# A change to a kernel

A Trainium2 kernel in raw Bass. Each change is traced through the code before it is run; then its result is given, and at the end why.

## The inputs

The reference program's inputs, by name, type and shape:

~~~text
x: float32 [64, 32, 256]
ctx_1024: float32 [64, 257, 256]
mask_Bx1xSxS2_bf0: bool [64, 1, 32, 257]
L0_xattn_q_w: float32 [256, 256]
L0_xattn_q_b: float32 [256]
L0_xattn_k_w: float32 [256, 256]
L0_xattn_k_b: float32 [256]
L0_xattn_v_w: float32 [256, 256]
L0_xattn_v_b: float32 [256]
L0_xattn_o_w: float32 [256, 256]
L0_xattn_o_b: float32 [256]
L0_attn_Wq: float32 [256, 256]
L0_attn_bq: float32 [256]
L0_attn_Wk: float32 [256, 256]
L0_attn_bk: float32 [256]
L0_attn_Wv: float32 [256, 256]
L0_attn_bv: float32 [256]
L0_attn_Wo: float32 [256, 256]
L0_attn_bo: float32 [256]
L0_ffn_weight: float8_e4m3fn [256, 256]
L0_ffn_weight_scale: float32 []
L0_ffn_bias: float32 [256]
L1_xattn_w_q: float32 [256, 256]
L1_xattn_b_q: float32 [256]
L1_xattn_w_k: float32 [256, 256]
L1_xattn_b_k: float32 [256]
L1_xattn_w_v: float32 [256, 256]
L1_xattn_b_v: float32 [256]
L1_xattn_w_o: float32 [256, 256]
L1_xattn_b_o: float32 [256]
L1_attn_gate_w1: float32 [256, 64]
L1_attn_gate_b1: float32 [64]
L1_attn_gate_w2: float32 [64, 32]
L1_attn_gate_b2: float32 [32]
L1_attn_U_w: float32 [256, 32]
L1_attn_V_w: float32 [256, 32]
L1_attn_conv_w: float32 [256, 3]
L1_attn_out_w: float32 [32, 256]
L1_attn_out_b: float32 [256]
L1_ffn_router_w: float32 [256, 8]
L1_ffn_router_b: float32 [8]
L1_ffn_sw1: float32 [256, 512]
L1_ffn_sb1: float32 [512]
L1_ffn_sw2: float32 [512, 256]
L1_ffn_sb2: float32 [256]
L1_ffn_rw1: float32 [8, 256, 512]
L1_ffn_rb1: float32 [8, 512]
L1_ffn_rw2: float32 [8, 512, 256]
L1_ffn_rb2: float32 [8, 256]
~~~

## The kernel

This version passes the check below. Parts that the changes do not touch are left out, as marked.

~~~python
from contextlib import ExitStack
import numpy as np
import concourse.bass as bass
from concourse import mybir
F32 = mybir.dt.float32
F32R = mybir.dt.float32r
BF16 = mybir.dt.bfloat16
I32 = mybir.dt.int32
U8 = mybir.dt.uint8
FP8 = mybir.dt.float8e4
ALU = mybir.AluOpType
ACT = mybir.ActivationFunctionType
AX = mybir.AxisListType
B, S, D = 64, 32, 256
SK = 257
SP = SK + SK % 2
P = 128
NT = B * S // P
# ... lines 19 to 23 left out
LAST = 32
KC = D // P
U = 4
# ... lines 27 to 36 left out
def build(nc, a):
    with ExitStack() as ctx:
        def sb(name, shape, dt=F32):
            return ctx.enter_context(nc.sbuf_tensor(name, shape, dt))
        def sem(name):
            return ctx.enter_context(nc.semaphore(name))
# ... lines 43 to 45 left out
        class Scratch(ExitStack):
            def __call__(self, name, shape, dt=F32):
                return self.enter_context(nc.sbuf_tensor(name, shape, dt))
        psum = ctx.enter_context(nc.psum_tensor("psum", [P, 8, 512], F32))
        x = sb("x", [P, NT, D])
        ln_rstd = sb("ln_rstd", [P, NT])
        ident = sb("ident", [P, P])
        eps = sb("eps", [P, 1])
        bn_out = sb("bn_out", [P, NT, 6])
        x_loaded = [sem(f"x_loaded{i}") for i in range(NT // U)]
        consts_loaded = sem("consts_loaded")
        consts_cast = sem("consts_cast")
        tables_loaded = sem("tables_loaded")
        x_tiles = a["x"].rearrange("(t p) c -> p t c", p=P)
        out_tiles = a["out"].rearrange("(t p) c -> p t c", p=P)
        x_stats = sem("x_stats")
        chain = sem("chain")
        chained = [0]
        passed = {}
        def hold(eng, semaphore, count):
            if eng not in passed:
                passed[eng] = sem(f"passed_{len(passed)}")
            eng.wait_ge(semaphore, count)
            eng.sem_inc(passed[eng], 1)
# ... lines 70 to 74 left out
        ln_ready, ln_step = sem("ln_ready"), sem("ln_step")
# ... lines 76 to 80 left out
        def group_ready(eng, layer, g):
            eng.wait_ge(ln_ready, layers.index(layer) * (NT // U) + g + 1)
        def pool_rstd(pool, stats, count, g):
            def done(*ins):
                for i in ins:
                    i.then_inc(ln_step, 1)
                ln_steps[0] += len(ins)
                pool.wait_ge(ln_step, ln_steps[0])
            own = slice(g * U, (g + 1) * U)
            rstd, shift = ln_rstd[:, own], ln_shift[:, own]
            diff, both, spread, var, root, power = (ln_work[:, n, :] for n in range(6))
            pool.wait_ge(stats, count)
            if ln_groups[0] > 0:
                pool.wait_ge(ln_ready, ln_groups[0])
            ln_groups[0] += 1
            done(nc.gpsimd.tensor_tensor(diff, bn_out[:, own, 1], bn_out[:, own, 4], ALU.subtract),
                 nc.gpsimd.tensor_tensor(spread, bn_out[:, own, 2], bn_out[:, own, 5], ALU.add),
                 nc.gpsimd.tensor_tensor(both, bn_out[:, own, 1], bn_out[:, own, 4], ALU.add))
            done(nc.gpsimd.tensor_tensor(diff, diff, diff, ALU.mult),
                 nc.gpsimd.tensor_scalar(spread, spread, 4.0 / D, 4.0 * EPS, ALU.mult, ALU.add),
                 nc.gpsimd.tensor_scalar(both, both, -0.5, None, ALU.mult))
            done(nc.gpsimd.tensor_tensor(var, spread, diff, ALU.add))
            done(nc.gpsimd.tensor_tensor(root, var, ln_power[:], ALU.pow))
            done(nc.gpsimd.tensor_tensor(power, root, root, ALU.mult))
            done(nc.gpsimd.tensor_tensor(power, power, var, ALU.mult))
            done(nc.gpsimd.tensor_scalar(power, power, -1.0, 3.0, ALU.mult, ALU.add))
            done(nc.gpsimd.tensor_tensor(rstd, root, power, ALU.mult))
            nc.gpsimd.tensor_tensor(shift, both, rstd, ALU.mult).then_inc(ln_ready, 1)
        class Small:
            def __init__(self, name, cross):
                self.name, self.cross = name, cross
        sm_xn = sb("sm_xn", [P, U, D])
        rope_cos = sb("rope_cos", [P, DH])
        rope_sin = sb("rope_sin", [P, DH])
        ident_b = sb("ident_b", [P, P], BF16)
        bias_rows = sb("bias_rows", [P, 1])
        bias_pick = sb("bias_pick", [P, P], BF16)
# ... lines 118 to 124 stand in the diff
        for name, cross in (("xattn0", True), ("attn0", False)):
            c = Small(name, cross)
# ... lines 127 to 132 stand in the diff
        sm_zeroed = sem("small_zeroed")
        XT, V, QK, SC, O, OUT = 0, 1, 2, 4, 6, 7
        def bank(u, k):
            return psum[:, 2 * u + k, :]
        def steps(depth, step):
            for s in range(len(smalls) * NT + depth):
                step(lambda d: (s - d, (s - d) % U), lambda d: 0 <= s - d < len(smalls) * NT)
        def layer(t):
# ... lines 141 to 146 stand in the diff
                for k in range(KC):
                    mm = nc.tensor.matmul(psum[:, OUT, 0:D], c.b_v[:, k, :], c.w_o[:, k, :], start=(k == 0), stop=(k == KC - 1))
                mm.then_inc(c.bias_product, 1)
            def step(n, live):
                if live(0):
# ... lines 152 to 158 stand in the diff
                if live(3):
                    t, u = n(3)
                    pe.wait_ge(sm["pT_ready"], t + 1)
                    pe.wait_ge(sm["v_ready"], t + 1)
                    if t > 0:
                        pe.wait_ge(sm["o_ready"], t)
                    for h in range(H):
                        for b in range(BT):
                            mm = nc.tensor.matmul(psum[strip(b), O, h * DO:(h + 1) * DO], sm_pT[strip(b), u, h * S:(h + 1) * S],
                                                  sm_v[strip(b), u, h, :], start=True, stop=True, skip_group_check=True)
                    mm.then_inc(sm["pv_done"], 1)
                if live(4):
# ... lines 171 to 174 left out
                    if t == U:
                        bias_product(smalls[1])
                    if t in (0, U):
                        pe.wait_ge(smalls[t // U].bias_ready, 1)
                    for k in range(KC):
                        mm = nc.tensor.transpose(psum[:, OUT, k * P:(k + 1) * P], sm_o[:, u, k * P:(k + 1) * P], ident[:])
                    mm.then_inc(sm["oT_done"], 1)
# ... lines 182 to 198 stand in the diff
                        pe.wait_ge(sm["bias_split"], 6 * smalls.index(c) + 6)
                    nc.tensor.matmul(psum[:, QK + t % 2, :], bias_pick[:], c.b_parts[:], start=False, stop=True,
                                     skip_group_check=True).then_inc(sm["qk_done"], 1)
# ... lines 202 to 213 stand in the diff
                if live(1):
                    t, u = n(1)
                    pe.wait_ge(sm["qT_ready"], t + 1)
                    pe.wait_ge(sm["kT_ready"], t + 1)
                    if t > 1:
                        pe.wait_ge(sm["shifted"], t - 1)
                    nc.tensor.matmul(psum[:, SC + t % 2, :], ident_b[:], causal_b[:].unsqueeze(1).broadcast_to([P, H, S]),
                                     start=True, stop=False, skip_group_check=True)
# ... lines 222 to 242 stand in the diff
                    if t >= U:
                        act.wait_ge(sm["xT_done"], t - U + 1)
                    if u == 0:
                        group_ready(act, layer(t).name, t % NT // U)
                    r = t % NT
                    nc.scalar.activation(sm_xn[:, u, :], x[:, r, :], ACT.Identity, bias=ln_shift[:, r:r + 1],
                                         scale=ln_rstd[:, r:r + 1]).then_inc(sm["norm_ready"], 1)
# ... lines 250 to 259 stand in the diff
                    if t >= U:
                        act.wait_ge(sm["pv_done"], t - U + 1)
                    nc.scalar.activation(sm_v[:, u, :, 0:DH], psum[:, V, 0:D].rearrange("p (h d) -> p h d", d=DH),
                                         ACT.Copy).then_inc(sm["v_ready"], 1)
# ... lines 264 to 277 stand in the diff
                                         ACT.Copy).then_inc(x1["last_high"], 1)
                if n(0)[0] == len(smalls) * NT + 1:
                    ffn_normalise(act, 0)
            steps(4, step)
        def small_vector(dve):
            def bias(c):
                dve.wait_ge(c.bias_product, 1)
                dve.wait_ge(c.weights_loaded, 16 * 3)
                nc.vector.tensor_tensor(c.b_o[:], psum[:, OUT, 0:D], c.b_o[:], ALU.add).then_inc(c.bias_ready, 1)
            dve.wait_ge(sm_zeroed, 2)
            heads = lambda v: v.rearrange("p (h d) -> p h d", d=DH)
            def step(n, live):
                if live(4):
                    t, u = n(4)
                    dve.wait_ge(sm["rinv_ready"], t + 1)
                    if t >= U:
# ... lines 294 to 299 stand in the diff
                    dve.wait_ge(sm["x_biased"], t + 1)
                    r = t % NT
                    nc.vector.tensor_tensor(x[:, r, :], psum[:, OUT, D:2 * D], x[:, r, :], ALU.add).then_inc(sm["x_updated"], 1)
                    if t == U - 1:
                        bias(smalls[1])
                if live(6):
                    t, u = n(6)
                    row_stats(dve, t % NT, sm["x_updated"], t + 1, sm["stats_ready"])
# ... lines 308 to 334 stand in the diff
                    nc.vector.tensor_tensor(sm_p[:, u, :].rearrange("p (h s) -> p h s", s=S),
                                            psum[:, SC + t % 2, :].rearrange("p (h s) -> p h s", s=S),
                                            sm_max[:, u, :].unsqueeze(2).broadcast_to([P, H, S]), ALU.subtract).then_inc(sm["shifted"], 1)
                if live(0) and n(0)[0] == NT - 1:
                    ffn_weights(dve)
# ... lines 340 to 345 stand in the diff
                    half = [P, 2 * H, DH // 2]
                    nc.vector.tensor_tensor(sn[:, :, 0:8], qk[:, :, 8:16], rope_sin[:, 0:8].unsqueeze(1).broadcast_to(half),
                                            ALU.mult).then_inc(sm["rope_parts"], 1)
                    nc.vector.tensor_tensor(sn[:, :, 8:16], qk[:, :, 0:8], rope_sin[:, 8:16].unsqueeze(1).broadcast_to(half),
                                            ALU.mult).then_inc(sm["rope_parts"], 1)
                    nc.vector.tensor_tensor(cs, qk, rope_cos[:].unsqueeze(1).broadcast_to([P, 2 * H, DH]),
                                            ALU.mult).then_inc(sm["rope_parts"], 1)
                if live(0):
                    t, u = n(0)
                    pair = lambda v: v.rearrange("p (i r d) -> p i r d", r=2, d=DH)
                    dve.wait_ge(sm["rope_parts"], 3 * (t + 1))
                    nc.vector.tensor_tensor(sm_k[:, t % 2, :, 0:4:3, :], pair(sm_cosd[:, t % 2, 1, :]), pair(sm_sind[:, t % 2, 1, :]),
# ... lines 358 to 363 stand in the diff
                    if t >= U:
                        dve.wait_ge(sm["pv_done"], t - U + 1)
                    nc.vector.transpose(sm_pT[:, u, :], sm_p[:, u, :]).then_inc(sm["pT_ready"], 1)
                if n(0)[0] == len(smalls) * NT + 2:
                    ffn_scales(dve, 0)
                if n(0)[0] == len(smalls) * NT + 3:
# ... lines 370 to 374 left out
        def pool_bias(pool, norm_ready, x_biased, bias_ready, b_o):
            pool.wait_ge(bias_ready, 1)
            with pool.Fori(0, NT) as t:
                pool.wait_ge(norm_ready, t + 1)
                nc.gpsimd.tensor_tensor(x[:, t, :], x[:, t, :], b_o, ALU.add).then_inc(x_biased, 1)
        def small_bias(eng, c):
            def split(ins):
                ins.then_inc(sm["bias_split"], 1)
                split.count += 1
                eng.wait_ge(sm["bias_split"], split.count)
            split.count = 6 * smalls.index(c)
            low = slice(2 * S, P)
            eng.wait_ge(c.qk_bias_loaded, 16)
            split(eng.tensor_copy(c.b_parts[:], c.b_qk[:]))
            split(eng.tensor_tensor(c.b_qk[:], c.b_qk[:], c.b_parts[:], ALU.subtract))
            split(eng.tensor_copy(c.b_parts[S:2 * S, :], c.b_qk[S:2 * S, :]))
            split(eng.tensor_copy(c.b_parts[low, :], c.b_qk[low, :]))
# ... lines 392 to 406 stand in the diff
                nc.gpsimd.tensor_tensor(x[:, r, :], x[:, r, :], c.b_o[:], ALU.add).then_inc(sm["x_biased"], 1)
                if t == 8:
                    small_bias(nc.gpsimd, smalls[1])
                if t >= 10 and t % U == 2 and (t - 10) // U < NT // U + 2:
                    g = (t - 10) // U
                    pool_rstd(pool, sm["stats_ready"], U * (g + 1), g % (NT // U))
                if t == 20:
                    x1_pool_weights(pool)
                if t == 23:
                    pool.wait_ge(x1["last_high"], 1)
                    nc.gpsimd.tensor_tensor(x1_cls[1][:], x1_cl[:], x1_cls[0][:].bitcast(F32), ALU.subtract).then_inc(x1["last_split"], 1)
# ... lines 418 to 422 left out
        f8 = {s: sem(f"ffn0_{s}") for s in (
            "weights_loaded", "w_ready", "norm_ready", "amax_ready", "scale_ready", "inv_ready", "scaled", "exponent_ready",
            "magic_ready", "added", "q_ready", "total_ready", "qT_done", "qT_ready", "out_done", "x_biased", "x_updated",
# ... lines 426 to 429 left out
        def ffn_weights(dve):
            dve.wait_ge(f8["weights_loaded"], 16 * 3)
# ... lines 432 to 438 left out
        def ffn_scales(dve, i):
            for u in range(U):
                dve.wait_ge(f8["norm_ready"], U * i + u + 1)
# ... lines 442 to 459 left out
        def ffn_outputs(dve, i):
            dve.wait_ge(f8["total_ready"], i + 1)
            for u in range(U):
                t = U * i + u
                dve.wait_ge(f8["out_done"], U * i + 2 * (u // 2 + 1))
# ... lines 465 to 469 left out
        def ffn_vector(dve):
            dve.wait_ge(x1["weights_loaded"], 16 * 9)
            dve.wait_ge(x1["bias_product"], 1)
            nc.vector.tensor_tensor(x1_bo[:], psum[:, 6, 0:D], x1_bo[:], ALU.add).then_inc(x1["bias_ready"], 1)
            for i in range(ROUNDS):
# ... lines 475 to 479 left out
                for u in range(U):
                    dve.wait_ge(f8["added"], U * i + u + 1)
                    nc.vector.tensor_tensor(f8_q[:, u, :], f8_xn[:, i % 2, u, :], f8_magic[:, u, :], ALU.subtract).then_inc(f8["q_ready"], 1)
            x1_context(dve, 0, 0)
            ffn_outputs(dve, ROUNDS - 1)
        def ffn_pool(pool):
            pool.wait_ge(f8["w_ready"], 1)
            pool_rstd(pool, sm["stats_ready"], NT + 3 * U, 2)
            for i in range(ROUNDS):
# ... lines 489 to 494 left out
                for u in range(U):
                    t = U * i + u
                    pool.wait_ge(f8["norm_ready"], t + 1)
# ... lines 498 to 502 left out
        def ffn_tensor(pe, i):
            pe.wait_ge(f8["w_ready"], 1)
            for v in range(PAIRS):
                pe.wait_ge(f8["q_ready"], U * i + 2 * v + 2)
                if i > 0:
                    pe.wait_ge(f8["qT_ready"], U * (i - 1) + 2 * v + 2)
# ... lines 509 to 513 left out
            for v in range(PAIRS):
                pe.wait_ge(f8["qT_ready"], U * i + 2 * v + 2)
                if i > 0:
                    pe.wait_ge(f8["x_updated"], U * (i - 1) + 2 * v + 2)
                for u in range(2 * v, 2 * v + 2):
                    for k in range(KC):
                        mm = nc.tensor.matmul(fed(u), f8_qT[:, u, k, :], f8_w[:, k, :], start=(k == 0), stop=(k == KC - 1),
                                              skip_group_check=True)
                mm.then_inc(f8["out_done"], 2)
        def ffn_normalise(act, i):
            group_ready(act, "ffn0", i)
            for u in range(U):
                t = U * i + u
                nc.scalar.activation(f8_xn[:, i % 2, u, :], x[:, t, :], ACT.Identity, bias=ln_shift[:, t:t + 1],
                                     scale=ln_rstd[:, t:t + 1]).then_inc(f8["norm_ready"], 1)
        def ffn_scalar(act):
# ... lines 530 to 537 left out
            for i in range(ROUNDS):
                if i + 1 < ROUNDS:
                    scale(i + 1)
                for v in range(PAIRS):
                    act.wait_ge(f8["qT_done"], U * i + 2 * v + 2)
                    if i > 0:
                        act.wait_ge(f8["out_done"], U * (i - 1) + 2 * v + 2)
                    nc.scalar.activation(f8_qT[:, 2 * v:2 * v + 2, :, :].rearrange("p u k s -> p (u k s)"),
                                         psum[:, v, :].bitcast(BF16)[:, 0:2 * D], ACT.Copy).then_inc(f8["qT_ready"], 2)
# ... lines 547 to 576 left out
        x1 = {s: sem(f"xattn1_{s}") for s in (
# ... lines 578 to 583 left out
        def x1_bias_product(pe):
            pe.wait_ge(x1["weights_loaded"], 16 * 9)
            pe.wait_ge(sm["o_ready"], len(smalls) * NT)
            for k in range(KC):
                mm = nc.tensor.matmul(psum[:, 6, 0:D], x1_bv[:, k, :], x1_wo[:, k, :], start=(k == 0), stop=(k == KC - 1))
            mm.then_inc(x1["bias_product"], 1)
        def vl_bank(g):
            return psum[:, 4 + g // 2, g % 2 * D:(g % 2 + 1) * D]
        def x1_last_values(pe):
            pe.wait_ge(x1["last_split"], 1)
            pe.wait_ge(x1["w_split"], 4)
# ... lines 595 to 599 left out
        def x1_last_scalar(act):
            for v in range(PAIRS):
                act.wait_ge(x1["vl_done"], 2 * (v + 1))
                nc.scalar.activation(x1_vl[:, 2 * v:2 * v + 2, :].rearrange("p g c -> p (g c)"), psum[:, 4 + v, :],
                                     ACT.Copy).then_inc(x1["vl_ready"], 2)
        def queries_tensor(pe, i):
            if i == 0:
                pe.wait_ge(x1["vl_ready"], NT // U)
            for v in range(PAIRS):
                pe.wait_ge(x1["norm_ready"], U * i + 2 * v + 2)
                if i > 0:
                    pe.wait_ge(x1["xT_ready"], PAIRS * (i - 1) + v + 1)
# ... lines 612 to 615 left out
                mm.then_inc(x1["xT_done"], 1)
            pe.wait_ge(x1["xT_ready"], PAIRS * (i + 1))
# ... lines 618 to 626 left out
        def queries_normalise(act, i):
            group_ready(act, "xattn1", i)
            if i > 0:
                act.wait_ge(x1["xT_done"], PAIRS * i)
            for u in range(U):
                t = U * i + u
                nc.scalar.activation(x1_xn[:, u, :], x[:, t, :], ACT.Identity, bias=ln_shift[:, t:t + 1],
                                     scale=ln_rstd[:, t:t + 1]).then_inc(x1["norm_ready"], 1)
        def queries_scalar(act, i):
            if i > 0:
                act.wait_ge(x1["q_done"], KC * i)
            for v in range(PAIRS):
                act.wait_ge(x1["xT_done"], PAIRS * i + v + 1)
# ... lines 640 to 645 left out
        def context_high(act, t, par, k):
            act.wait_ge(x1["ctx_loaded"], 16 * (t + 1))
            nc.scalar.activation(x1_cs[par][0][:, k, :], x1_ctx[:, k, :], ACT.Copy).then_inc(x1["ctx_high"], 1)
# ... lines 649 to 682 left out
        def exact(out, pairs, first, last, **kw):
            for n, (v, w) in enumerate(pairs):
                mm = nc.tensor.matmul(out, v, w, start=(first and n == 0), stop=(last and n == len(pairs) - 1), **kw)
            return mm
        def parts(v, w):
            return ((v[0], w[0]), (v[0], w[1]), (v[1], w[0]))
# ... lines 689 to 695 left out
        def x1_piece(pe, n, t, par, there):
# ... lines 697 to 717 left out
            elif kind == "plT":
                low = LAST * ((t - 1) % U)
# ... lines 720 to 900 left out
                nc.gpsimd.tensor_copy(high[:], w[:]).then_inc(x1["w_split"], 1)
                pool.wait_ge(x1["w_split"], 1 if w is x1_wk else 3)
                nc.gpsimd.tensor_tensor(low[:], w[:], high[:].bitcast(F32), ALU.subtract).then_inc(x1["w_split"], 1)
        def x1_context(eng, t, par):
            high, low = x1_cs[par]
# ... lines 906 to 1007 left out
        def mix_tensor(pe):
            pe.wait_ge(mx["weights_loaded"], 16 * 7)
            pe.wait_ge(mx["one_ready"], 2)
            for i in range(ROUNDS):
# ... lines 1012 to 1035 left out
                for v in range(PAIRS):
                    for n in range(2):
                        u = 2 * v + n
                        mm = nc.tensor.matmul(mixed(v)[:, n * D:(n + 1) * D], mx_glob[:, u * P:(u + 1) * P], mx_wo[:], start=False, stop=True,
                                              skip_group_check=True)
# ... lines 1041 to 1047 left out
        def mix_scalar(act):
            nc.scalar.preload_act_table(ACT.Sigmoid)
            act.wait_ge(mx["weights_loaded"], 16 * 7)
            def take(i):
                if i > 1:
                    act.wait_ge(mx["y_ready"], KC * (i - 1))
                for v in range(PAIRS):
                    act.wait_ge(mx["xT_done"], U * i + 2 * v + 2)
                    source = turned(v).rearrange("p (u k s) -> p k u s", u=2, k=KC)
                    own = slice(v * 2 * P, (v + 1) * 2 * P)
# ... lines 1058 to 1217 left out
        def moe_list(dve):
# ... lines 1219 to 1226 left out
            nc.vector.tensor_scalar(me_token[:], me_goal[:], B * S - 1, None, ALU.bitwise_and).then_inc(me["list_ready"], 1)
# ... lines 1228 to 1294 left out
        def tokens_place(act):
            ready(act, "high_ready", 1)
            nc.scalar.activation(me_place[:, :, 0], me_at, ACT.Copy, scale=me_row1[:, 0:1]).then_inc(me["place_ready"], 1)
# ... lines 1298 to 1321 left out
        def slot_tensor(pe):
# ... lines 1323 to 1335 left out
            for i in range(SLOTS + 1):
# ... lines 1337 to 1356 left out
                own = e
                if i + 1 < SLOTS:
                    e = expert_of(pe, i + 1)
        def slot_scalar(act):
            def turn(i):
# ... lines 1362 to 1364 left out
                nc.scalar.activation(me_sT[:, i % 2].rearrange("p k s -> p (k s)"), psum[:, 4 + i % 2, 0:D], ACT.Copy).then_inc(me["sT_ready"], 1)
# ... lines 1366 to 1424 left out
        def moe_sync(sp):
# ... lines 1426 to 1429 left out
            for dst, src in ((me_keep, "keep"), (me_one, "one"), (me_first, "first"), (me_count, "count"), (me_lane, "lane"),
                             (me_tile, "tile"), (me_spare, "spare"), (me_row1, "row1"), (me_again, "again")):
                sp.dma_start(dst[:], a[f"moe1_{src}"]).then_inc(me["weights_loaded"], 16)
# ... lines 1433 to 1437 left out
            for gr in range(NG):
                ready(sp, "norm_ready", TG * (gr + 1))
# ... lines 1440 to 1454 left out
        with Scratch() as scratch:
            f8_xn = scratch("f8_xn", [P, 2, U, D])
            f8_magic = scratch("f8_magic", [P, U, D])
            f8_q = scratch("f8_q", [P, U, D], BF16)
            f8_qT = scratch("f8_qT", [P, U, KC, P], BF16)
            f8_amax = scratch("f8_amax", [P, U])
# ... lines 1461 to 1492 stand in the diff
            x1_s = scratch("x1_s", [P, G, SK])
            x1_xT = scratch("x1_xT", [P, KC, U * P])
            x1_qT = scratch("x1_qT", [P, KC, NT * P])
            x1_mask = [scratch(f"x1_mask{n}", [P, BT, SK], BF16) for n in range(2)]
            x1_cs = [[scratch(f"x1_ctx{par}{n}", [P, KC, BT * SP], F32R) for n in ("h", "l")] for par in range(2)]
            x1_qs = scratch("x1_qs", [P, 2, KC, BT, 2 * S])
# ... lines 1499 to 1508 left out
        with Scratch() as scratch:
# ... lines 1510 to 1516 left out
        with Scratch() as scratch:
# ... lines 1518 to 1573 left out
        def _(sp):
            def x_group(i):
                sp.dma_start(x[:, U * i:U * (i + 1), :], x_tiles[:, U * i:U * (i + 1), :]).then_inc(x_loaded[i], 16)
            def small_weights(c):
                for w, dst in (("w_o", c.w_o), ("b_v", c.b_v), ("b_o", c.b_o)):
                    sp.dma_start(dst[:], a[f"{c.name}_{w}"]).then_inc(c.weights_loaded, 16)
            def context(c, u):
                sp.dma_start(sm_cT[:, u], a["ctx32"][u]).then_inc(c.ctx_loaded[u], 16)
            first, second = smalls
            x_group(0)
            sp.dma_start(first.w_qkv[:], a[f"{first.name}_w_qkv"]).then_inc(first.qkv_loaded, 16)
# ... lines 1585 to 1592 left out
            sp.dma_start(second.w_qkv[:], a[f"{second.name}_w_qkv"]).then_inc(second.qkv_loaded, 16)
# ... lines 1594 to 1596 left out
            sp.dma_start(f8_bits[:], a["ffn0_w"]).then_inc(f8["weights_loaded"], 16)
            sp.dma_start(f8_ws[:], a["ffn0_ws"]).then_inc(f8["weights_loaded"], 16)
            sp.dma_start(f8_bias[:], a["ffn0_bias"]).then_inc(f8["weights_loaded"], 16)
            c = small["xattn0"]
            for t in range(U, NT):
                sp.wait_ge(sm["v_done"], t - U + 1)
                sp.dma_start(sm_cT[:, t % U], a["ctx32"][t]).then_inc(c.ctx_loaded[t % U], 16)
            for dst, src in ((x1_wq, "wq"), (x1_wk, "wk"), (x1_wv, "wv"), (x1_wo, "wo"), (x1_bq, "bq"), (x1_bk, "bk"),
                             (x1_bv, "bv"), (x1_bo, "bo"), (x1_cl, "cl")):
                sp.dma_start(dst[:], a[f"xattn1_{src}"]).then_inc(x1["weights_loaded"], 16)
            for dst, src in ((mx_w[:], "w"), (mx_b1[:], "b1"), (mx_w2[:], "w2"), (mx_b2[on_u, :], "b2"), (mx_conv[:], "conv"),
                             (mx_wo[:], "wo"), (mx_keep[on_v, :], "keep")):
                sp.dma_start(dst, a[f"mix1_{src}"]).then_inc(mx["weights_loaded"], 16)
            for dst, src in ((me_ws, "ws"), (me_b1, "b1"), (me_b2, "b2"), (me_rw, "rw"), (me_rb, "rb")):
                sp.dma_start(dst[:], a[f"moe1_{src}"]).then_inc(me["weights_loaded"], 16)
            sp.dma_start(x1_ctx[:], a["ctx"][0]).then_inc(x1["ctx_loaded"], 16)
            sp.dma_start(x1_mask8[:], a["mask"][0]).then_inc(x1["mask_loaded"], 16)
            with sp.Fori(1, NT) as t:
                hold(sp, x1["ctx_split"], t)
                sp.dma_start(x1_ctx[:], a["ctx"][t]).then_inc(x1["ctx_loaded"], 16)
# ... lines 1617 to 1620 left out
        def _(pe):
            pe.wait_ge(consts_loaded, 16 * 5)
# ... lines 1623 to 1637 left out
        def _(act):
            act.dma_start(smalls[0].b_qk[:], a[f"{smalls[0].name}_b_qk"]).then_inc(smalls[0].qk_bias_loaded, 16)
            for dst, src in ((ident, "ident"), (bias_rows, "bias_rows"), (causal, "causal"), (rope_cos, "rope_cos"),
                             (rope_sin, "rope_sin")):
                act.dma_start(dst[:], a[src]).then_inc(consts_loaded, 16)
# ... lines 1643 to 1659 left out
        def _(dve):
            for i in range(NT // U):
                dve.wait_ge(x_loaded[i], 16)
                for t in range(U * i, U * (i + 1)):
# ... lines 1664 to 1669 stand in the diff
            x1_vector(dve)
            mix_vector(dve)
            moe_gates(dve)
            moe_slots(dve)
# ... lines 1674 to 1679 left out
        def _(pool):
# ... lines 1681 to 1684 left out
            nc.gpsimd.memset(sm_k[:], 0.0).then_inc(sm_zeroed, 1)
# ... lines 1686 to 1691 left out
def layout(inputs):
# ... lines 1693 to 1695 left out
    wide = lambda v: np.ascontiguousarray(np.broadcast_to(v.reshape(1, -1), (P, v.size)))
# ... lines 1697 to 1786 left out
~~~

## The check

Each version is built for the chip and then run in the instruction-level simulator with its race detector on. The run must end, and the outputs must be finite and agree with the reference within bounds. A version can fail by a data race, a semaphore race, a deadlock, NaN or inf, wrong values, a read of memory that it has not written, or a refusal by the build. The simulator fills memory that was never written with NaN and refuses most reads of bytes that still belong to an earlier tile. The race detector takes semaphore waits and drains, with what follows from them, as order. Queue order serves between TensorE's matmuls and transposes, except in the row-tile case below; on another engine it does not order a compute instruction's write after an earlier compute instruction's read, whatever the distance. It also counts as data races, when nothing orders them, two engines on one PSUM bank and 32-partition quadrant, reads included; two matmuls from different row tiles of one tiling mode into one bank and quadrant; and two Pool instructions in which different Q7 cores both read or both write the same 16 partitions, the cores being counted from each operand's start partition. A wait on an engine's compute instruction covers its earlier compute instructions. Most reads of SBUF or PSUM bytes last written under another tensor's name are refused, padding included.

## Change 1, to the kernel above

~~~diff
--- before.py
+++ after.py
@@ -118,7 +118,7 @@
         causal = sb("causal", [P, S])
         causal_b = sb("causal_b", [P, S], BF16)
         sm = {s: sem(f"small_{s}") for s in (
-            "bias_split", "norm_ready", "xT_done", "xT_ready", "qk_done", "v_done", "v_ready", "rope_parts", "q_roped", "k_roped",
+            "bias_split", "norm_ready", "xT_done", "xT_ready", "xT_split", "cT_high", "cT_split", "oT_split", "qk_done", "v_done", "v_ready", "rope_parts", "q_roped", "k_roped",
             "qT_ready", "kT_ready", "scores_done", "max_ready", "shifted", "exp_ready", "pT_ready", "pv_done", "rinv_ready",
             "o_ready", "oT_done", "oT_ready", "out_done", "x_biased", "x_updated", "stats_ready")}
         smalls = []
@@ -127,6 +127,7 @@
             c.weights_loaded, c.bias_product = sem(f"{name}_weights_loaded"), sem(f"{name}_bias_product")
             c.bias_ready, c.qk_bias_loaded = sem(f"{name}_bias_ready"), sem(f"{name}_qk_bias_loaded")
             c.qkv_loaded = sem(f"{name}_qkv_loaded")
+            c.w_high, c.w_split = sem(f"{name}_w_high"), sem(f"{name}_w_split")
             c.ctx_loaded = [sem(f"{name}_ctx_loaded{u}") for u in range(U if cross else 0)]
             smalls.append(c)
         small = {c.name: c for c in smalls}
@@ -141,6 +142,36 @@
             return smalls[t // NT]
         def strip(b):
             return slice(S * b, S * b + S)
+        def w_part(c, n):
+            own = slice(n * D, (n + 1) * D)
+            return ((c.w_qkv[:, :, own], c.w_qkvs[0][:, :, own], c.w_qkvs[1][:, :, own]) if n < 3 else
+                    (c.w_o[:], c.w_os[0][:], c.w_os[1][:]))
+        def w_high(act, c, n):
+            w, high, _ = w_part(c, n)
+            if n == 0:
+                act.wait_ge(c.qkv_loaded, 16)
+            if n == 3:
+                act.wait_ge(c.weights_loaded, 16 * 3)
+            nc.scalar.activation(high, w, ACT.Copy).then_inc(c.w_high, 1)
+        def w_low(dve, c, n):
+            w, high, low = w_part(c, n)
+            dve.wait_ge(c.w_high, n + 1)
+            if n == 3:
+                dve.wait_ge(c.bias_product, 1)
+            nc.vector.tensor_tensor(low, w, high.bitcast(F32), ALU.subtract).then_inc(c.w_split, 1)
+        def w_pool(pool, c, n):
+            w, high, low = w_part(c, n)
+            pool.wait_ge(c.qkv_loaded, 16)
+            if n == 3:
+                pool.wait_ge(c.weights_loaded, 16 * 3)
+                pool.wait_ge(c.bias_product, 1)
+            nc.gpsimd.tensor_copy(high, w).then_inc(c.w_high, 1)
+            pool.wait_ge(c.w_high, n + 1)
+            nc.gpsimd.tensor_tensor(low, w, high.bitcast(F32), ALU.subtract).then_inc(c.w_split, 1)
+        def context_low(pool, t):
+            pool.wait_ge(sm["cT_high"], t + 1)
+            nc.gpsimd.tensor_tensor(sm_cTs[1][:, t % 2], sm_cT[:, t % U], sm_cTs[0][:, t % 2].bitcast(F32),
+                                    ALU.subtract).then_inc(sm["cT_split"], 1)
         def small_tensor(pe):
             def bias_product(c):
                 pe.wait_ge(c.weights_loaded, 16 * 3)
@@ -152,7 +183,7 @@
                     t, u = n(0)
                     pe.wait_ge(sm["norm_ready"], t + 1)
                     if t > 0:
-                        pe.wait_ge(sm["xT_ready"], t)
+                        pe.wait_ge(sm["xT_split"], t)
                     for k in range(KC):
                         mm = nc.tensor.transpose(psum[:, XT, k * P:(k + 1) * P], sm_xn[:, u, k * P:(k + 1) * P], ident[:])
                     mm.then_inc(sm["xT_done"], 1)
@@ -182,17 +213,24 @@
                 if live(0):
                     t, u = n(0)
                     c = layer(t)
-                    kv = sm_cT if c.cross else sm_xT
-                    pe.wait_ge(c.qkv_loaded, 16)
-                    pe.wait_ge(sm["xT_ready"], t + 1)
+                    own = lambda vs, k: [v[:, t % 2, k, :] for v in vs]
+                    pe.wait_ge(c.w_split, 1 if c.cross else 2)
+                    pe.wait_ge(sm["xT_split"], t + 1)
                     if t > 1:
                         pe.wait_ge(sm["rope_parts"], 3 * (t - 1))
                     if c.cross:
-                        pe.wait_ge(c.ctx_loaded[u], 16 // U * (t - u) + 16)
-                    for s in range(2):
                         for k in range(KC):
-                            nc.tensor.matmul(psum[:, QK + t % 2, s * D:(s + 1) * D], (kv if s else sm_xT)[:, u, k, :],
-                                             c.w_qkv[:, k, s * D:(s + 1) * D], start=(s + k == 0), stop=False, skip_group_check=True)
+                            exact(psum[:, QK + t % 2, 0:D], parts(own(sm_xTs, k), [w[:, k, 0:D] for w in c.w_qkvs]), k == 0, False,
+                                  skip_group_check=True)
+                        pe.wait_ge(sm["cT_split"], t + 1)
+                        pe.wait_ge(c.w_split, 2)
+                        for k in range(KC):
+                            exact(psum[:, QK + t % 2, D:2 * D], parts(own(sm_cTs, k), [w[:, k, D:2 * D] for w in c.w_qkvs]), False, False,
+                                  skip_group_check=True)
+                    else:
+                        for k in range(KC):
+                            exact(psum[:, QK + t % 2, :], parts(own(sm_xTs, k), [w[:, k, 0:2 * D] for w in c.w_qkvs]), k == 0, False,
+                                  skip_group_check=True)
                     if t == 0:
                         pe.wait_ge(consts_cast, 3)
                     if t % NT == 0:
@@ -202,12 +240,13 @@
                 if live(0):
                     t, u = n(0)
                     c = layer(t)
-                    kv = sm_cT if c.cross else sm_xT
+                    kv = sm_cTs if c.cross else sm_xTs
                     if t > 0:
                         pe.wait_ge(sm["v_ready"], t)
+                    pe.wait_ge(c.w_split, 3)
                     for k in range(KC):
-                        mm = nc.tensor.matmul(psum[:, V, 0:D], kv[:, u, k, :], c.w_qkv[:, k, 2 * D:3 * D],
-                                              start=(k == 0), stop=(k == KC - 1))
+                        mm = exact(psum[:, V, 0:D], parts([v[:, t % 2, k, :] for v in kv], [w[:, k, 2 * D:3 * D] for w in c.w_qkvs]),
+                                   k == 0, k == KC - 1)
                     mm.then_inc(sm["v_done"], 1)
                     if t == 0:
                         bias_product(smalls[0])
@@ -222,21 +261,31 @@
                     for i in range(H // 2):
                         for b in range(BT):
                             mm = nc.tensor.matmul(psum[strip(b), SC + t % 2, i * 2 * S:(i + 1) * 2 * S],
-                                                  sm_qT[strip(b), u, i * S:(i + 1) * S], sm_kT[strip(b), u, i * 2 * S:(i + 1) * 2 * S],
+                                                  sm_qT[strip(b), t % 2, i * S:(i + 1) * S], sm_kT[strip(b), t % 2, i * 2 * S:(i + 1) * 2 * S],
                                                   start=False, stop=True, skip_group_check=True)
                     mm.then_inc(sm["scores_done"], 1)
                 if live(4):
                     t, u = n(4)
                     c = layer(t)
-                    pe.wait_ge(sm["oT_ready"], t + 1)
+                    pe.wait_ge(sm["oT_split"], t + 1)
+                    pe.wait_ge(c.w_split, 4)
                     for k in range(KC):
-                        mm = nc.tensor.matmul(psum[:, OUT, D:2 * D], sm_oT[:, u, k, :], c.w_o[:, k, :],
-                                              start=(k == 0), stop=(k == KC - 1))
+                        mm = exact(psum[:, OUT, D:2 * D], parts([v[:, t % 2, k, :] for v in sm_oTs], [w[:, k, :] for w in c.w_os]),
+                                   k == 0, k == KC - 1)
                     mm.then_inc(sm["out_done"], 1)
             steps(4, step)
         def small_scalar(act):
             nc.scalar.preload_act_table(ACT.Exp)
             act.wait_ge(sm_zeroed, 2)
+            def context_high(t):
+                act.wait_ge(smalls[0].ctx_loaded[t % U], 16 // U * (t - t % U) + 16)
+                if t > 1:
+                    act.wait_ge(sm["v_done"], t - 1)
+                nc.scalar.activation(sm_cTs[0][:, t % 2].rearrange("p k s -> p (k s)"), sm_cT[:, t % U].rearrange("p k s -> p (k s)"),
+                                     ACT.Copy).then_inc(sm["cT_high"], 1)
+            for part in range(3):
+                w_high(act, smalls[0], part)
+            context_high(0)
             def step(n, live):
                 if live(0):
                     t, u = n(0)
@@ -250,10 +299,12 @@
                 if live(0):
                     t, u = n(0)
                     act.wait_ge(sm["xT_done"], t + 1)
-                    if t >= U:
-                        act.wait_ge(sm["v_done"], t - U + 1)
-                    nc.scalar.activation(sm_xT[:, u, :, :].rearrange("p k s -> p (k s)"), psum[:, XT, 0:D],
+                    if t > 1:
+                        act.wait_ge(sm["v_done"], t - 1)
+                    nc.scalar.activation(sm_xTs[0][:, t % 2].rearrange("p k s -> p (k s)"), psum[:, XT, 0:D],
                                          ACT.Copy).then_inc(sm["xT_ready"], 1)
+                    if t == 0:
+                        context_high(1)
                 if live(1):
                     t, u = n(1)
                     act.wait_ge(sm["v_done"], t + 1)
@@ -264,14 +315,20 @@
                 if live(4):
                     t, u = n(4)
                     act.wait_ge(sm["oT_done"], t + 1)
-                    if t >= U:
-                        act.wait_ge(sm["out_done"], t - U + 1)
-                    nc.scalar.activation(sm_oT[:, u, :, :].rearrange("p k s -> p (k s)"), psum[:, OUT, 0:D],
+                    if t > 1:
+                        act.wait_ge(sm["out_done"], t - 1)
+                    nc.scalar.activation(sm_oTs[0][:, t % 2].rearrange("p k s -> p (k s)"), psum[:, OUT, 0:D],
                                          ACT.Copy).then_inc(sm["oT_ready"], 1)
                 if live(2):
                     t, u = n(2)
                     act.wait_ge(sm["shifted"], t + 1)
                     nc.scalar.activation(sm_p[:, u, :], sm_p[:, u, :], ACT.Exp, scale=DH ** -0.5).then_inc(sm["exp_ready"], 1)
+                if live(0):
+                    t, u = n(0)
+                    if t == 0:
+                        w_high(act, smalls[0], 3)
+                    if 0 < t < NT - 1:
+                        context_high(t + 1)
                 if n(0)[0] == 20:
                     act.wait_ge(x1["weights_loaded"], 16 * 9)
                     nc.scalar.activation(x1_cls[0][:].rearrange("p k c -> p (k c)"), x1_cl[:].rearrange("p k c -> p (k c)"),
@@ -294,6 +351,12 @@
                         dve.wait_ge(sm["oT_done"], t - U + 1)
                     nc.vector.tensor_tensor(heads(sm_o[:, u, :]), psum[:, O, 0:H * DO].rearrange("p (h d) -> p h d", d=DO)[:, :, 0:DH],
                                             sm_rinv[:, u, :].unsqueeze(2).broadcast_to([P, H, DH]), ALU.mult).then_inc(sm["o_ready"], 1)
+                if live(0):
+                    t, u = n(0)
+                    dve.wait_ge(sm["xT_ready"], t + 1)
+                    nc.vector.tensor_tensor(sm_xTs[1][:, t % 2].rearrange("p k s -> p (k s)"), psum[:, XT, 0:D],
+                                            sm_xTs[0][:, t % 2].rearrange("p k s -> p (k s)").bitcast(F32),
+                                            ALU.subtract).then_inc(sm["xT_split"], 1)
                 if live(5):
                     t, u = n(5)
                     dve.wait_ge(sm["out_done"], t + 1)
@@ -308,27 +371,28 @@
                 if live(1):
                     t, u = n(1)
                     dve.wait_ge(sm["k_roped"], t + 1)
-                    if t >= U:
-                        dve.wait_ge(sm["scores_done"], t - U + 1)
-                    nc.vector.transpose(sm_kT[:, u, :], sm_k[:, t % 2, :, :, :].rearrange("p i r d -> p (i r d)")).then_inc(sm["kT_ready"], 1)
+                    if t > 1:
+                        dve.wait_ge(sm["scores_done"], t - 1)
+                    nc.vector.transpose(sm_kT[:, t % 2, :], sm_k[:, t % 2, :, :, :].rearrange("p i r d -> p (i r d)")).then_inc(sm["kT_ready"], 1)
                 if live(2):
                     t, u = n(2)
                     dve.wait_ge(sm["scores_done"], t + 1)
                     nc.vector.tensor_reduce(sm_max[:, u, :], psum[:, SC + t % 2, :].rearrange("p (h s) -> p h s", s=S), AX.X,
                                             ALU.max).then_inc(sm["max_ready"], 1)
+                if live(4):
+                    t, u = n(4)
+                    dve.wait_ge(sm["oT_ready"], t + 1)
+                    nc.vector.tensor_tensor(sm_oTs[1][:, t % 2].rearrange("p k s -> p (k s)"), psum[:, OUT, 0:D],
+                                            sm_oTs[0][:, t % 2].rearrange("p k s -> p (k s)").bitcast(F32),
+                                            ALU.subtract).then_inc(sm["oT_split"], 1)
                 if live(3):
                     t, u = n(3)
                     dve.wait_ge(sm["pv_done"], t + 1)
                     nc.vector.reciprocal(sm_rinv[:, u, :], psum[:, O, DH:H * DO:DO]).then_inc(sm["rinv_ready"], 1)
                 if live(1):
                     t, u = n(1)
-                    dve.wait_ge(sm["rope_parts"], 3 * (t + 1))
-                    nc.vector.tensor_tensor(sm_q[:, t % 2, :], sm_cosd[:, t % 2, 0, :], sm_sind[:, t % 2, 0, :],
-                                            ALU.add).then_inc(sm["q_roped"], 1)
-                if live(1):
-                    t, u = n(1)
                     dve.wait_ge(sm["q_roped"], t + 1)
-                    nc.vector.transpose(sm_qT[:, u, :], sm_q[:, t % 2, :]).then_inc(sm["qT_ready"], 1)
+                    nc.vector.transpose(sm_qT[:, t % 2, :], sm_q[:, t % 2, :]).then_inc(sm["qT_ready"], 1)
                 if live(2):
                     t, u = n(2)
                     dve.wait_ge(sm["max_ready"], t + 1)
@@ -340,6 +404,8 @@
                 if live(0):
                     t, u = n(0)
                     dve.wait_ge(sm["qk_done"], t + 1)
+                    if t > 1:
+                        dve.wait_ge(sm["q_roped"], t - 1)
                     qk = heads(psum[:, QK + t % 2, :])
                     cs = heads(sm_cosd[:, t % 2, :, :].rearrange("p s c -> p (s c)"))
                     sn = heads(sm_sind[:, t % 2, :, :].rearrange("p s c -> p (s c)"))
@@ -358,6 +424,7 @@
                                             ALU.add).then_inc(sm["k_roped"], 1)
                     if t == 0:
                         bias(smalls[0])
+                        w_low(dve, smalls[0], 3)
                 if live(2):
                     t, u = n(2)
                     dve.wait_ge(sm["exp_ready"], t + 1)
@@ -392,15 +459,27 @@
             split(eng.tensor_tensor(c.b_qk[low, :], c.b_qk[low, :], c.b_parts[low, :], ALU.subtract))
             split(eng.tensor_copy(c.b_parts[low, :], c.b_qk[low, :]))
         def small_pool(pool):
-            for g in range(NT // U):
-                pool_rstd(pool, x_stats, U * (g + 1), g)
-                if g == 0:
-                    pool.wait_ge(consts_loaded, 16 * 5)
-                    nc.gpsimd.tensor_copy(bias_pick[:], bias_rows[:].broadcast_to([P, P])).then_inc(consts_cast, 1)
-                    nc.gpsimd.tensor_copy(ident_b[:], ident[:]).then_inc(consts_cast, 1)
-                    nc.gpsimd.tensor_copy(causal_b[:], causal[:]).then_inc(consts_cast, 1)
+            pool_rstd(pool, x_stats, U, 0)
+            pool.wait_ge(consts_loaded, 16 * 5)
+            nc.gpsimd.tensor_copy(bias_pick[:], bias_rows[:].broadcast_to([P, P])).then_inc(consts_cast, 1)
+            nc.gpsimd.tensor_copy(ident_b[:], ident[:]).then_inc(consts_cast, 1)
+            nc.gpsimd.tensor_copy(causal_b[:], causal[:]).then_inc(consts_cast, 1)
+            context_low(pool, 0)
             for t in range(len(smalls) * NT):
                 r, c = t % NT, layer(t)
+                if t + 1 < NT:
+                    context_low(pool, t + 1)
+                pool.wait_ge(sm["rope_parts"], 3 * (t + 1))
+                if t > 1:
+                    pool.wait_ge(sm["qT_ready"], t - 1)
+                nc.gpsimd.tensor_tensor(sm_q[:, t % 2, :], sm_cosd[:, t % 2, 0, :], sm_sind[:, t % 2, 0, :],
+                                        ALU.add).then_inc(sm["q_roped"], 1)
+                if 0 <= t < NT // U - 1:
+                    pool_rstd(pool, x_stats, U * (t + 2), t + 1)
+                if 3 <= t < 6:
+                    w_pool(pool, smalls[1], t - 3)
+                if t == 9:
+                    w_pool(pool, smalls[1], 3)
                 if r == 0:
                     pool.wait_ge(c.bias_ready, 1)
                 pool.wait_ge(sm["norm_ready"], t + 1)
@@ -1461,32 +1540,40 @@
             f8_scale = scratch("f8_scale", [P, U])
             f8_inv = scratch("f8_inv", [P, U])
             f8_total = scratch("f8_total", [P, 2, U])
+            scratch("f8_room", [P, 4])
+            for c in smalls:
+                c.w_qkv = scratch(f"{c.name}_w_qkv", [P, KC, 3 * D])
+                c.w_o = scratch(f"{c.name}_w_o", [P, KC, D])
             f8_int = scratch("f8_int", [P, KC * D], I32)
             f8_mag = scratch("f8_mag", [P, KC * D], I32)
             f8_high = scratch("f8_high", [P, KC * D])
             f8_byte = scratch("f8_byte", [P, KC * D], U8)
             for c in smalls:
-                c.w_qkv = scratch(f"{c.name}_w_qkv", [P, KC, 3 * D])
-                c.w_o = scratch(f"{c.name}_w_o", [P, KC, D])
+                c.w_qkvs = [scratch(f"{c.name}_w_qkvh", [P, KC, 3 * D], F32R)]
+                c.w_os = [scratch(f"{c.name}_w_oh", [P, KC, D], F32R)]
                 c.b_qk = scratch(f"{c.name}_b_qk", [P, 2 * D])
                 c.b_parts = scratch(f"{c.name}_b_parts", [P, 2 * D], BF16)
                 c.b_v = scratch(f"{c.name}_b_v", [P, KC, P])
                 c.b_o = scratch(f"{c.name}_b_o", [P, D])
-            sm_xT = scratch("sm_xT", [P, U, KC, P])
+            sm_xTs, sm_cTs, sm_oTs = ([scratch(f"sm_{v}T{n}", [P, 2, KC, P], F32R) for n in ("h", "l")] for v in ("x", "c", "o"))
             sm_cT = scratch("sm_cT", [P, U, KC, P])
             sm_cosd = scratch("sm_cosd", [P, 2, 2, D])
             sm_sind = scratch("sm_sind", [P, 2, 2, D])
             sm_q = scratch("sm_q", [P, 2, D])
             sm_k = scratch("sm_k", [P, 2, H // 2, 4, DH])
-            sm_qT = scratch("sm_qT", [P, U, D])
-            sm_kT = scratch("sm_kT", [P, U, 2 * D])
+            sm_qT = scratch("sm_qT", [P, 2, D])
+            sm_kT = scratch("sm_kT", [P, 2, 2 * D])
             sm_v = scratch("sm_v", [P, U, H, DO])
             sm_p = scratch("sm_p", [P, U, H * S])
             sm_max = scratch("sm_max", [P, U, H])
             sm_rinv = scratch("sm_rinv", [P, U, H])
             sm_pT = scratch("sm_pT", [P, U, H * S])
             sm_o = scratch("sm_o", [P, U, D])
-            sm_oT = scratch("sm_oT", [P, U, KC, P])
+        with Scratch() as scratch:
+            scratch("small_room", [P, 2 * U * D + U * D + U * D + 3 * U + 2 * U + 4])
+            for c in smalls:
+                c.w_qkvs.append(scratch(f"{c.name}_w_qkvl", [P, KC, 3 * D], F32R))
+                c.w_os.append(scratch(f"{c.name}_w_ol", [P, KC, D], F32R))
         with Scratch() as scratch:
             x1_p = scratch("x1_p", [P, J, SK])
             x1_k = scratch("x1_k", [P, 2, KC, SP])
@@ -1664,6 +1751,8 @@
                     nc.vector.bn_stats(bn_out[:, t, :], x[:, t, :]).then_inc(x_stats, 1)
                 if i == 0:
                     small_bias(nc.vector, smalls[0])
+                    for part in range(3):
+                        w_low(dve, smalls[0], part)
             dve.wait_ge(consts_loaded, 16 * 5)
             small_vector(dve)
             ffn_vector(dve)
~~~

### Trace

1. Hunks in order.
- Semaphores: `xT_split`, `cT_high`, `cT_split`, `oT_split`; `w_high` and `w_split` per layer, 8 new in all.
- Helpers: `w_part`, `w_high`, `w_low`, `w_pool`, `context_low`.
- PE: XT reuse waits `xT_split`; QK, V and OUT products become three-term F32R products; `sm_qT`/`sm_kT` are indexed by `t % 2`.
- ACT: `context_high`, weight highs, two-slot `sm_xTs[0]` and `sm_oTs[0]`.
- DVE: lows of xT and oT from banks XT and OUT; q addition removed; `q_roped` wait before rope; `w_low`.
- Pool: context lows, q addition, layer-1 weight splits, `pool_rstd` groups 1 to 3 moved into the loop.
- SBUF: `w_qkv`/`w_o` moved behind `f8_room`; highs added; lows in a second Scratch behind `small_room`.

2. Weight aliasing. Does each low lie exactly on its source? NT = 16, U = 4, D = 256, KC = 2. Before `w_qkv` the first Scratch holds 8192 + 4096 + 2048 + 2048 + 16 + 16 + 16 + 32 + 16 = 16480 bytes. `small_room` is 4·(2048 + 1024 + 1024 + 12 + 8 + 4) = 16480. Both then lay out 6144, 2048, 6144, 2048, so the raw sizes coincide. Should every 16-byte tensor be padded separately to 32, the offsets would differ by 64 bytes. The Trainium skill does not say how this allocator rounds, so this remains a risk without a printed failure.

3. Given equal offsets, is a source read after its low replaced it? `w_low` waits `c.w_high` ≥ n+1, so the high copy of part n is finished. Parts are disjoint columns, and `low = w - high` reads each element at the address it writes. For n = 3 the other reader is `bias_product`; both `w_low` and `w_pool` wait `c.bias_product`. PE then reads the bytes under the low's name, its last writer. `f8_int` starts after the 16384 weight bytes, so `ffn_weights` at tile 15 touches none of them.

4. Are weight counts met? Layer 0: ACT raises `w_high` to 3, and DVE raises `w_split` to 3 after x group 0. PE needs 1, 2, then 3 for V(0). At the end of ACT step 0 comes high 3; DVE produces low 3 after `bias(smalls[0])`; PE needs 4 only at step 4. Layer 1: Pool makes parts 0 to 2 at t = 3, 4, 5 and part 3 at t = 9. Its bias product is issued in PE step 8, before QK(8), so Pool step 9 does not hold it back. The first layer-1 QK is t = 16. Each counter has one incrementing engine.

5. Bank XT. ACT reads it and raises `xT_ready`; DVE waits t+1 and then reads; PE writes the next tile after `xT_split` ≥ t. ACT's next read needs that PE write. All three accesses are chained, and no same-bank overlap is left.

6. Slots of `sm_xTs`. At t = 2 ACT waits `v_done` ≥ 1: tile 0's Q, K and V products precede that completion on PE. DVE's low write follows `xT_ready`, hence inherits it. ACT overwriting high also follows DVE's read, because PE waited `xT_split` before V. At t = 31 the wait is 30, covering tile 29, the same slot.

7. Context slots. ACT calls `context_high` for 0, 1 (inside step 0), then 2 to 15 at the ends of steps 1 to 14: sixteen increments. Pool calls `context_low` for 0, then 1 to 15. High(2) waits `v_done` ≥ 1, releasing slot 0. For t = 4 the load wait is 4·4+16 = 32, the second DMA on `ctx_loaded[0]`. SP reloads `sm_cT[0]` only after `v_done` ≥ 1, and PE's QK(0) waited `cT_split` ≥ 1, which follows both the ACT and Pool reads.

8. OUT bank. PE transposes `sm_o`, ACT copies, DVE waits `oT_ready` and subtracts, PE's output product waits `oT_split`. Before the next transposes PE has thus already passed the previous split. Lines 171 to 174 hold the remaining bank wait and are left out. `sm_oTs` slots at t = 2 wait `out_done` ≥ 1, which covers the readers of tile 0. `bias_product(smalls[1])` at live(4) t = 4 is followed by the `bias_ready` wait.

9. q addition on Pool. It waits `rope_parts` 3(t+1), and from t = 2 `qT_ready` ≥ t-1, so `sm_q[t % 2]` has been transposed. DVE rewrites `sm_cosd`/`sm_sind` at t = 2 after `q_roped` ≥ 1. The removed DVE block carried only the rope wait; its two replacements cover both directions. kT(t) waits `scores_done` ≥ t-1 before writing slot t%2; qT follows later in the same DVE step under that wait.

10. Does the longer loop close into a deadlock? Step 7, a middle trip: PE QK(7) needs Pool low(7), at the start of Pool step 6. That needs ACT high(7), at the end of ACT step 6, after exp(4) and thus DVE `shifted`(4) of DVE step 6. DVE reaches it after qT(5), from Pool step 5, whose `context_low(6)` needs ACT step 5. oT_split(2) in DVE step 6 needs ACT oT(2), which precedes ACT's exp in step 6, and PE oT(2), which precedes QK(6). Every edge goes earlier. Step 0: Pool needs high(1), produced in ACT's step 0 right after `xT_ready`; `bias_ready` follows rope(0), not the q result. In the last trips context waits vanish and DVE steps drain.

11. Moved `pool_rstd`: group 1 at t = 0, 2 at t = 1, 3 at t = 2. ACT norm(4) needs `ln_ready` ≥ 2, given in Pool step 0. Pool's x write of tile 4 waits `norm_ready` ≥ 5, hence the statistics of that group. At t = 10 `stats_ready` ≥ 4 comes from DVE step 9. No missing order appears.

12. Accumulation. In cross tiles only the first Q term has start true, clearing the bank; K's first term finds clear bits and overwrites, as the Trainium skill's PSUM page describes for groups on disjoint columns. The bias product then adds. In self tiles one start covers 512 columns, one bank. OUT's D:2D start clears bits, not data, in 0:D. V starts alone.

13. Operands. Pool reads only SBUF; each DVE subtraction has at most one PSUM input; F32R tensors are written as F32R and viewed as F32 for subtraction. `parts` supplies high·high, high·low and low·high, which keeps values close to fp32.

14. Space. Growth is 16384 + 16 + 12288 − 8192 − 2048 − 4096 = 14352 bytes for the small phase. The total cannot be formed, with most persistent tensors left out; the semaphore total is equally unseen.

15. Weighing: no printed wait is missing and no cycle forms. The riskiest access is the in-place weight low, held by `dve.wait_ge(c.w_high, n + 1)`, the `bias_product` wait and the 16480-byte match, with allocator rounding and total space as residual doubts. A pass is forecast.

Verdict before the run: it passes the check (chance of passing: 69 in 100).

### Result

The version failed with a data race.

~~~text
RaceCondition: Single-core race (core 0)
WRITE(xattn0_w_qkvl) without proper synchronization with prior op READ(xattn0_w_qkv) which is Activation instruction #9, but this WRITE is only synchronized with Activation instructions through #7.
Prior Instruction I-13230 : ACT Activation out=[dt.float32r@xattn0_w_qkvh_set+512:[[1536, 128], [768, 2], [1, 256]]] in=[dt.float32@xattn0_w_qkv_set+512:[[1536, 128], [768, 2], [1, 256]], 0, 1, 0] func=ActivationFunctionType.Copy  update:S[xattn0_w_high]++1
Current Instruction I-15916 : DVE TensorTensor wait:S[xattn0_w_high]>=1 out=[dt.float32r@xattn0_w_qkvl_set:[[1536, 128], [768, 2], [1, 256]]] in=[dt.float32@xattn0_w_qkv_set:[[1536, 128], [768, 2], [1, 256]], dt.float32@xattn0_w_qkvh_set:[[1536, 128], [768, 2], [1, 256]]] op=AluOpType.subtract  update:S[xattn0_w_split]++1
~~~

## Trying a fix

Step 2 named this fault as its residual risk. With its 64-byte shift, the part-0 write of `xattn0_w_qkvl` starts 16 columns low: its second block covers 752 to 1007 of `xattn0_w_qkv`, cutting columns 752 to 767 of ACT #9's `+512` read; waiting only through #7 leaves that unordered.

~~~diff
--- before.py
+++ after.py
@@ -1571,5 +1571,7 @@
             sm_o = scratch("sm_o", [P, U, D])
         with Scratch() as scratch:
-            scratch("small_room", [P, 2 * U * D + U * D + U * D + 3 * U + 2 * U + 4])
+            scratch("small_room", [P, 2 * U * D + U * D + U * D])
+            for room, width in enumerate((U, U, U, 2 * U, 4)):
+                scratch(f"small_room{room}", [P, width])
             for c in smalls:
                 c.w_qkvs.append(scratch(f"{c.name}_w_qkvl", [P, KC, 3 * D], F32R))
~~~

Separate room tensors copy the five small sizes of the first Scratch, so per-tensor rounding gives both layouts equal offsets, and each low covers exactly its source. Both layers and `w_o` follow the same prefix. The room stays below the first Scratch's extent, with no new count. If the detector compared strided operands by their outer bounds, disjoint parts would still collide; later steps remain untested. Step 2's rounding explains #9 rather than #8, so a pass is likelier. Chance of passing: 77 in 100.

The patched version passed the check.

The pass bears out the layout cause: no wait changed, only the room, and the race is gone. The patch cures the overlap and gives up nothing that the change set out to do. That the shift was exactly 64 bytes is not proven; any rounding that the mirrored tensors reproduce would give the same pass. No other printed alias needs mending. The patched version was not run on a chip.

## Why change 1 failed

A low may replace its source in place only if none of its writes lands on source elements that are still to be read. The waits here ensure that when every element of the low lies on the element that it is computed from. The allocator, whose code is not printed, fixes the offsets, and equal sums of raw bytes need not make equal offsets: five small tensors and one tensor of their total size need not end at the same address.

On shifted bases the overlap is real on a chip too, and one more wait would order the accesses without saving the data. With a shift of 64 bytes, part 0 of the low would replace 16 columns of part 2 that the subtraction of part 2 still has to read. On matching bases the parts are disjoint, and `dve.wait_ge(c.w_high, n + 1)` is enough, as the passing run shows with that line untouched.

Before the change there was no low: PE read `w_qkv` itself, so nothing in the reading of these weights rested on two offsets being equal.

The trace in hindsight. Step 2 found the danger and went no further: "this remains a risk without a printed failure." Step 3 then began "Given equal offsets", and its argument that the parts are disjoint columns holds only under that condition. Carrying the 64-byte case into it would have shown elements 752 to 767 of part 2 under the write of part 0, a race that the wait for one count does not order.

Step 15's "no printed wait is missing" was borne out: the patched version adds none. What was missing was the layout, and there the step counted "the 16480-byte match" in the version's favour although step 2 had just said why equal raw sizes may not suffice. The byte sums themselves recount correctly.

To carry over. When a tensor must lie exactly on another under a second name, build the space before it so that it rounds as the original does: tensors of the same sizes are the plain way, and a single total serves only where rounding adds nothing, as the patch keeps it for the four large tensors. Also test the waits with a shifted base, not only the ideal columns.
